# A change to a kernel

A Trainium2 kernel in raw Bass. Each change is traced through the code before it is run; then its result is given, and at the end why.

## The inputs

The reference program's inputs, by name, type and shape:

~~~text
x: float32 [6250, 96]
src: int32 [100000]
dst: int32 [100000]
edge_attr_4: float32 [100000, 4]
L0_gnn_W: float32 [96, 96]
L0_gnn_b: float32 [96]
L1_gnn_W_node: float32 [96, 96]
L1_gnn_b_node: float32 [96]
L1_gnn_g_node: float32 [96]
L1_gnn_beta_node: float32 [96]
L1_gnn_W_edge: float32 [4, 96]
L1_gnn_b_edge: float32 [96]
L1_gnn_g_edge: float32 [96]
L1_gnn_beta_edge: float32 [96]
L1_gnn_W_msg: float32 [288, 96]
L1_gnn_b_msg: float32 [96]
L1_gnn_g_msg: float32 [96]
L1_gnn_beta_msg: float32 [96]
L2_gnn_Wl1: float32 [96, 96]
L2_gnn_bl1: float32 [96]
L2_gnn_Wr1: float32 [96, 96]
L2_gnn_Wl2: float32 [96, 96]
L2_gnn_bl2: float32 [96]
L2_gnn_Wr2: float32 [96, 96]
L3_gnn_W1l: float32 [96, 96]
L3_gnn_b1: float32 [96]
L3_gnn_W1r: float32 [96, 96]
L3_gnn_W2l: float32 [96, 96]
L3_gnn_b2: float32 [96]
L3_gnn_W2r: float32 [96, 96]
~~~

## The kernel

This version passes the check below. Parts that the changes do not touch are left out, as marked.

~~~python
import math
from contextlib import ExitStack
import numpy as np
import concourse.bass as bass
from concourse import mybir
P = 128
F = 96
CH = 4
TE = CH * P
RING = 4
GT = 7
GC = GT * P
EDGE_DIM = 4
MSG_EPS = 1e-7
EPS = 1e-5
BIG = 1e38
HC = 8
PARTS = 3
AK = PARTS * PARTS * EDGE_DIM
SLOTS = 4
REPEAT = 1024
NOW = CH - 1
MATRICES = ["W0", "W_node", "W_src", "W_dst", "W_ef"]
BIAS = {"W0": 0}
CONVS = 4
COLUMNS = ["b_node", "g_node", "beta_node", "b_edge", "g_edge", "beta_edge", "b_msg", "g_msg", "beta_msg"]
SOFT, MESSAGE = range(2)
PASSES = [SOFT, MESSAGE]
def joints(n_edges):
    return math.ceil(edge_tiles(n_edges) / P)
def edge_tiles(n_edges):
    return RING * math.ceil(n_edges / (TE * RING))
def node_tiles(n_nodes):
    return GT * math.ceil(n_nodes / (P * GT))
def wait(eng, semaphore, value):
    if not (isinstance(value, int) and value <= 0):
        eng.wait_ge(semaphore, value)
class Chain:
    def __init__(self, eng, semaphore):
        self.eng, self.semaphore, self.base, self.n = eng, semaphore, 0, 0
    def do(self, instruction):
        self.n += 1
        instruction.then_inc(self.semaphore, 1)
        self.eng.wait_ge(self.semaphore, self.base + self.n)
def build(nc, n_edges, x_in, src_in, dst_cols_in, dst_before_in, dst_seq_in, src_cols_in, node_cols_in, next_row_in,
# ... lines 46 to 48 left out
    ALU = mybir.AluOpType
    ACT = mybir.ActivationFunctionType
    X = mybir.AxisListType.X
    n_nodes = x_in.shape[0]
    ET = edge_tiles(n_edges)
    EI = ET // RING
    EP = ET * TE
    NT = node_tiles(n_nodes)
    NG = NT // GT
    NP = NT * P
    FULL = n_nodes // P
    REST = n_nodes - FULL * P
    SEQ = EP // P
    CN = EP // P
    CB = math.ceil(CN / P)
    HI = CN // HC // 2
    EXT = joints(n_edges)
    KB = NT + EXT
    JOBS = EXT + NT
    assert n_nodes < NP and EXT == 2 and TE <= 2048 and JOBS == 51 and SLOTS == 4
    PARTS_F = PARTS * F
    SCATTERS = math.ceil(n_edges / P)
    ctx = ExitStack()
    with ctx:
        def sb(name, shape, t=f32):
            return ctx.enter_context(nc.sbuf_tensor(name, shape, t))
        def dram(name, shape, t=f32):
            return nc.dram_tensor(name, shape, t, kind="Internal").ap()
        def sem(name):
            return ctx.enter_context(nc.semaphore(name))
        def ring_sems(name):
            return [sem(f"{name}{s}") for s in range(RING)]
        def sems(suffix, names):
            return {n: sem(f"{n}_{suffix}") for n in names.split()}
# ... lines 83 to 88 left out
        CELLS = JOBS * P * KB * P
# ... lines 90 to 99 left out
        def node_rows(table, g):
            return table.rearrange("(k p) f -> p k f", p=P)[:, bass.ds(g * GT, GT), :]
# ... lines 102 to 104 left out
        W = {n: sb(f"m_{n}", [F, F]) for n in MATRICES if n not in BIAS}
# ... lines 106 to 119 left out
        def of_group(t, g):
            return t[:, bass.ds(g * GT, GT)]
# ... lines 122 to 124 left out
        def parts_of(tensor):
            used = [0]
            def part(parts, width):
                used[0] += width
                assert used[0] <= tensor.shape[1], (used[0], tensor.shape)
                return tensor[0:parts, used[0] - width:used[0]]
            return part
# ... lines 132 to 137 left out
        idx_src = [sb(f"idx_src{h}", [P, 2 * CH], i32) for h in range(RING // 2)]
        ranks = sb("ranks", [P, RING, TE], i8)
        flags = sb("flags", [F, RING, TE], i8)
        attr = sb("attr", [AK, RING, TE], bf16)
# ... lines 142 to 145 left out
        parts_of_y = [t[:, 0:KB * PARTS_F // 2].bitcast(bf16).rearrange("p (b c f) -> p b c f", c=PARTS, f=F)
                      for t in (early, second)]
        soft = parts_of(second)
        max_ring = soft(F, 1 + RING * TE)
        decay = soft(F, 2 * TE).rearrange("p (b e) -> p b e", b=2)
        weight = soft(F, 2 * TE).rearrange("p (b e) -> p b e", b=2)
        weighted = soft(F, 2 * TE).rearrange("p (b e) -> p b e", b=2)
        message = parts_of(second)
        h_ring = message(F, 2 * TE).rearrange("p (b e) -> p b e", b=2)
        msg_ring = message(F, RING * TE).rearrange("p (b e) -> p b e", b=RING)
        rank_hot = message(P, 2 * TE).rearrange("p (b e) -> p b e", b=2)
        keys = message(P, RING * TE).rearrange("p (b e) -> p b e", b=RING)
        same = message(P, CH * TE // 2).bitcast(bf16).rearrange("p (c e) -> p c e", c=CH)
        nodes = parts_of(second)
        grp, xg, res, sq, ng, dg = [nodes(P, GT * F).rearrange("p (k f) -> p k f", f=F) for _ in range(6)]
        fa, fx = nodes(F + 1, GC), nodes(F, GC)
        first = parts_of(area)
        seq_now, seq_before, seq_int, bits = [first(P, SEQ).bitcast(i32) for _ in range(4)]
        before_int, started = first(P, CN).bitcast(i32), first(1, CN)
# ... lines 165 to 182 left out
        key_rows = cells(P, CB * P).rearrange("p (b n) -> p b n", n=P)
        next_row, next_cols = sb("next_row", [P, ET], i32), sb("next_cols", [P, EXT], i32)
        joint_row, joint_block = sb("joint_row", [P, ET]), sb("joint_block", [P, EXT])
        joint_low, joint_tile = sb("joint_low", [P, EXT], i32), sb("joint_tile", [P, EXT], i32)
        joint_at, joint_cell = sb("joint_at", [P, EXT]), sb("joint_cell", [P, EXT], i32)
# ... lines 188 to 197 left out
        weigh = sb("weigh", [P, TE + (CH - 1) * P], bf16)
        early_cols = slice(0, (CH - 1) * P)
        own_cols = slice((CH - 1) * P, CH * P)
        iota_p, node_number = sb("iota_p", [P, 1]), sb("node_number", [P, NT])
        rank8 = setup(P, CB * P // 4).bitcast(i8).rearrange("p (b n) -> p b n", n=P)
        others, all_with = sb("others", [P, NT]), sb("all_with", [P, 1])
# ... lines 204 to 207 left out
        total, below = sb("total", [P, NT]), sb("below", [P, NT])
        ef_sum, ef_sq = sb("ef_sum", [F, ET]), sb("ef_sq", [F, ET])
        mg_sum, mg_sq = sb("mg_sum", [F, ET]), sb("mg_sq", [F, ET])
        nd_sum, nd_sq = sb("nd_sum", [F, NG]), sb("nd_sq", [F, NG])
        mu, var, tmp = sb("mu", [F, 1]), sb("var", [F, 1]), sb("tmp", [F, 1])
        s_ef, t_ef = sb("s_ef", [F, 1]), sb("t_ef", [F, 1])
        s_nd, t_nd = sb("s_nd", [F, 1]), sb("t_nd", [F, 1])
        s_mg, t_mg = sb("s_mg", [F, 1]), sb("t_mg", [F, 1])
        msg_bias = sb("msg_bias", [F, 1])
        diag_s, diag_t = sb("diag_s", [F, F]), sb("diag_t", [F, F])
        s_row, t_row = sb("s_row", [P, F]), sb("t_row", [P, F])
# ... lines 219 to 222 left out
        centre, root_of = sb("centre", [P, 2, 2]), sb("root_of", [P, 2])
        layer_out = sb("layer_out", [P, 2, F])
        turned_in = sb("turned_in", [F + 1, 2, P])
        floor_of, above = sb("floor_of", [F, 2, P]), sb("above", [F, 2, P])
        spare = sb("spare", [P, 2])
        rest1, rest2 = sb("rest1", [P, F]), sb("rest2", [P, F])
        ps = ctx.enter_context(nc.psum_tensor("ps", [P, 8, 512], f32))
        def bank(b, parts=P, width=512):
            return ps[0:parts, b, 0:width]
        def node_major(b):
            return ps[:, b:b + 2, :].rearrange("p b (k n) -> p (b k) n", n=P)
        def feature_major(b):
            return ps[0:F, b:b + 2, :].rearrange("p b n -> p (b n)")[:, 0:GC]
        weights_landed, x_landed = sem("weights_landed"), sem("x_landed")
        cols_landed, seq_landed = sem("cols_landed"), sem("seq_landed")
        pool_step, consts_made = sem("pool_step"), sem("consts_made")
        dve_step = sem("dve_step")
        flag_made = sem("flag_made")
        attr_in_landed, attr_split, w_split = sem("attr_in_landed"), sem("attr_split"), sem("w_split")
        setup_stored = sem("setup_stored")
        WEIGHTS = len(MATRICES) + len(BIAS) + CONVS + len(COLUMNS)
        SETUP_STORES = 2 + 2 + 2 * PARTS * PARTS + CB
        ranks_summed, ranks_made = sem("ranks_summed"), sem("ranks_made")
        starts_made = sem("starts_made")
        hot_made, hot_used, deg_counted, deg_made, prefix_summed = (
            sem("hot_made"), sem("hot_used"), sem("deg_counted"), sem("deg_made"), sem("prefix_summed"))
        index_made, relu_made = sem("index_made"), sem("relu_made")
        ef_coefs_made, ef_bias_summed, msg_bias_made = sem("ef_coefs_made"), sem("ef_bias_summed"), sem("msg_bias_made")
        diags_made, rows_spread = sem("diags_made"), sem("rows_spread")
        idx_landed, flags_landed, attr_landed, ranks_landed = [
            [sem(f"{name}{h}") for h in range(RING // 2)]
            for name in ("idx_landed", "flags_landed", "attr_landed", "ranks_landed")]
        src_gathered = ring_sems("src_gathered")
        window_landed = ring_sems("window_landed")
        sums_stored = ring_sems("sums_stored")
        ends_landed = [sem(f"ends_landed{b}") for b in range(2)]
        ends_ready = sem("ends_ready")
        var_summed, rooted = sem("var_summed"), sem("rooted")
        coef_var_made, coef_rooted = sem("coef_var_made"), sem("coef_rooted")
        gathers_begun = sem("gathers_begun")
        EDGE = "turned summed back copied"
        edge = [sems(f"e{p}", EDGE + {SOFT: " hid hrelu squared maxed scored parted expd weighed wrapped",
                                      MESSAGE: " hid hrelu squared relued placed counted"}[kind])
                for p, kind in enumerate(PASSES)]
        node = [sems(f"n{p}", "copied mixed normed kept taken"
                     + {SOFT: " prepared turned turned2 copied2 src_made src_kept dst_made dst_kept dst_stored stored nh_made"
                              " nh_kept nh_squared"}.get(kind, ""))
                for p, kind in enumerate(PASSES)]
        cells_in_landed, cells_made, joint_cells_made = sem("cells_in_landed"), sem("cells_made"), sem("joint_cells_made")
        keys_turned, keys_kept, keys_stored = sem("keys_turned"), sem("keys_kept"), sem("keys_stored")
        keys_landed = [sem(f"keys_landed{h}") for h in range(RING // 2)]
        zeros_made, adj_cleared, marked, redirected, adj_made = (
            sem("zeros_made"), sem("adj_cleared"), sem("marked"), sem("redirected"), sem("adj_made"))
        scatters_begun, last_redirected = sem("scatters_begun"), sem("last_redirected")
        elsewhere_made = sem("elsewhere_made")
        slot_landed = [sem(f"slot_landed{s}") for s in range(SLOTS)]
        out_landed = [sem(f"out_landed{b}") for b in range(2)]
        conv = sems("conv", "summed_up reduced extended joined posted turned evicted projected zkept split kept centred rooted"
                            " floored expd")
        def two_back(base, k):
            return base + (max(k - 1, 0) if isinstance(k, int) else k - 1)
        def over_tiles(eng, lead, lag=None):
            lead(0, 0)
            for s in range(RING):
                lead((s + 1) // RING, (s + 1) % RING)
                if lag:
                    lag(0, s)
            with eng.Fori(1, EI - 1) as u:
                for s in range(RING):
                    lead(u + (s + 1) // RING, (s + 1) % RING)
                    if lag:
                        lag(u, s)
            for s in range(RING):
                if s + 1 < RING:
                    lead(EI - 1, s + 1)
                if lag:
                    lag(EI - 1, s)
        def tile_before(step, u, s):
            if s:
                step(u, s - 1)
            elif not isinstance(u, int) or u:
                step(u - 1, RING - 1)
# ... lines 305 to 325 left out
        def group_before(step, g):
            if not isinstance(g, int) or g:
                step(g - 1)
# ... lines 329 to 344 left out
        def wait_for_tables(eng, p):
            if PASSES[p] == MESSAGE:
                eng.wait_ge(node[p - 1]["stored"], 16 * NG)
                eng.wait_ge(node[p - 1]["dst_stored"], 16 * NT)
        def norms_before(p):
            return NG * p
        def nothing(*where):
            pass
        block = ctx.enter_context(nc.Block())
        @block.sync
        def _(sp):
# ... lines 356 to 370 left out
            for k, n in enumerate(COLUMNS):
                sp.dma_start(col[n][:, :], columns_in[k, :, :]).then_inc(weights_landed, 16)
            sp.dma_start(next_row[:, :], next_row_in.to_broadcast([P, ET])).then_inc(cells_in_landed, 16)
            sp.dma_start(next_cols[:, :], next_cols_in).then_inc(cells_in_landed, 16)
            sp.wait_ge(attr_split, 1)
# ... lines 376 to 401 left out
            def clear(tile, h):
                sp.dma_start(adj_halves[bass.ds(tile, 1), :, h, :].rearrange("a p c -> (a p) c"), zeros)\
                  .then_inc(adj_cleared, 16)
# ... lines 405 to 411 left out
            for p, kind in enumerate(PASSES):
# ... lines 413 to 415 left out
                def load(u, h):
# ... lines 417 to 429 left out
                    if kind == MESSAGE:
                        wait(sp, e["counted"], t + 2 - RING)
                        sp.dma_start(keys[:, s:s + 2, :].rearrange("p s e -> p (s e)"),
                                     keys_t[one, :].to_broadcast([P, 2 * TE])).then_inc(keys_landed[h], 16)
                    wait(sp, e["summed"], t + 2 - RING)
                    sp.dma_start(flags[:, s:s + 2, :].rearrange("p s e -> p (s e)"),
                                 flag_t[p][one, :].to_broadcast([F, 2 * TE])).then_inc(flags_landed[h], 16)
                    if kind == SOFT:
                        clear(u, h)
                    else:
                        wait(sp, e["turned"], t + 2 - RING)
                        sp.dma_start(ranks[:, s:s + 2, :].rearrange("p s e -> p (s e)"),
                                     ranks_t[one, :].to_broadcast([P, 2 * TE])).then_inc(ranks_landed[h], 16)
                        for c in range(2 * CH):
                            sp.dma_start(dst_rows[:, s + c // CH, c % CH, :], dst_table[bass.ds(firsts[c], P), :])\
# ... lines 445 to 450 left out
                def store(g):
                    sp.wait_ge(n["src_kept"], g + 1)
                    sp.dma_start(node_rows(src_table, g), xg).then_inc(n["stored"], 16)
# ... lines 454 to 464 left out
                def fill(j, lane, nth):
                    if isinstance(j, int) and j < SLOTS:
                        wait(sp, conv["summed_up"], q * JOBS - (JOBS - 1 - lane) % SLOTS if q else 0)
                    else:
                        sp.wait_ge(conv["summed_up"], j + (q * JOBS - SLOTS + 1))
                    joint = isinstance(j, int) and j < EXT
                    at = NT + j if joint else j - EXT
                    width = NT if joint else KB
                    tile = adj[at, :, 0:width * P] if isinstance(at, int) else \
                        adj[bass.ds(at, 1), :, :].rearrange("a p c -> (a p) c")
                    sp.dma_start(slots[:, lane, 0:width, :].rearrange("p b n -> p (b n)"), tile).then_inc(slot_landed[lane], 16)
# ... lines 476 to 479 left out
        def _(pool):
# ... lines 481 to 496 left out
            def iota(t, pattern, step):
                return nc.gpsimd.iota(t, pattern=pattern, base=0, channel_multiplier=step,
                                      allow_small_or_imprecise_dtypes=True)
# ... lines 500 to 520 left out
            for p, kind in enumerate(PASSES):
# ... lines 522 to 526 left out
                def gather(u, s):
                    use, t = p * EI + u, u * RING + s
                    wait(pool, idx_landed[s // 2], (use + 1) * 16)
                    wait(pool, e["turned"], t - RING + 1)
                    pool.sem_inc(gathers_begun, 1)
                    for c in range(CH):
                        pool.indirect_dma_start(out=src_rows[:, s, c, :], out_offset=None, in_=gather_table[p],
                                                in_offset=bass.IndirectOffsetOnAxis(ap=idx_src[s // 2][:, s % 2 * CH + c:s % 2 * CH + c + 1], axis=0))\
                            .then_inc(src_gathered[s], 16)
                def scatter(u, s):
                    wait(pool, redirected, u * RING + s + 1)
                    pool.sem_inc(scatters_begun, 1)
                    for c in range(NOW):
                        if isinstance(u, int) and (u * RING + s) * CH + c >= SCATTERS:
                            return
                        pool.indirect_dma_start(
                            out=adj_all, out_offset=bass.IndirectOffsetOnAxis(ap=cell_ring[:, s, c:c + 1], axis=0),
                            in_=copies_ring[:, s, c:c + 1], in_offset=None).then_inc(adj_made, 16)
                def scatter_of_two_before(u, s):
                    if s >= 2:
                        scatter(u, s - 2)
                    elif not isinstance(u, int) or u:
                        scatter(u - 1, RING + s - 2)
# ... lines 550 to 561 left out
                def ends_of(g):
                    groups = p * len(range(g % 2, NG, 2)) + g // 2 + 1
                    pool.wait_ge(ends_landed[g % 2], 16 * GT * groups)
                    pool.sem_inc(ends_ready, 1)
# ... lines 566 to 594 left out
        def _(pe):
# ... lines 596 to 605 left out
            def count(number, b, start=False, stop=False):
                pe.wait_ge(hot_made, number + 1)
                for c in range(HC):
                    last = nc.tensor.matmul(bank(0, P, NT), hot_lo[:, b, :, c], hot_hi[:, b, :, c],
                                            start=start and c == 0, stop=stop and c == HC - 1)
                return last
# ... lines 612 to 627 left out
            for p, kind in enumerate(PASSES):
                e, n = edge[p], node[p]
                def project(u, s):
                    t = u * RING + s
                    wait(pe, attr_landed[s // 2], (p * EI + u + 1) * 16)
                    wait(pe, e["hrelu"], t - 1)
                    nc.tensor.matmul(bank(6 + s % 2, F), w_edge_parts[:, :], attr[:, s, :], start=True, stop=True)\
                      .then_inc(e["hid"], 1)
                def turn(u, s):
                    t = u * RING + s
                    wait(pe, src_gathered[s], (p * EI + u + 1) * 16 * CH)
                    wait(pe, e["weighed"] if kind == SOFT else e["summed"], t - 1)
                    for c in range(CH):
                        last = nc.tensor.transpose(ps[0:F, s % 2, c * P:(c + 1) * P], src_rows[:, s, c, :], ident[:, :])
                    last.then_inc(e["turned"], 1)
                def score(u, s):
                    t = u * RING + s
                    wait(pe, e["hrelu"], t + 1)
                    wait(pe, e["relued"], t - 1)
                    nc.tensor.matmul(bank(s % 2, F), w_ef_scaled[:, :], h_ring[:, s % 2, :], start=True, stop=False)
                    wait(pe, src_gathered[s], (p * EI + u + 1) * 16 * CH)
                    wait(pe, window_landed[s], (u + 1) * 16 * CH)
                    wait(pe, e["placed"], t + 1)
                    for c in range(CH):
                        at = slice(c * P, (c + 1) * P)
                        nc.tensor.matmul(ps[0:F, s % 2, at], src_rows[:, s, c, :], ident[:, :], start=False, stop=False)
                        last = nc.tensor.matmul(ps[0:F, s % 2, at], dst_rows[:, s, c, :], rank_hot[:, s % 2, at],
                                                start=False, stop=c == CH - 1)
                    last.then_inc(e["turned"], 1)
                def turn_back(u, s):
                    t = u * RING + s
                    wait(pe, e["summed"], t + 1)
                    wait(pe, e["copied"], t - 1)
                    for r, b in ((sum_ring, 2), (num_ring, 4))[0:2 if kind == SOFT else 1]:
                        for c in range(CH):
                            last = nc.tensor.transpose(ps[:, b + s % 2, c * F:(c + 1) * F],
                                                       r[:, (s * CH + c) * P:(s * CH + c + 1) * P], ident[0:F, 0:F])
                    last.then_inc(e["back"], 1)
                def turn_and_project(u, s):
                    turn(u, s)
                    project(u, s)
                def score_and_turn_back(u, s):
                    score(u, s)
                    tile_before(turn_back, u, s)
                if kind == SOFT:
                    over_tiles(pe, turn_and_project, lambda u, s: tile_before(turn_back, u, s))
                    turn_back(EI - 1, RING - 1)
                elif kind == MESSAGE:
                    pe.wait_ge(ef_coefs_made, 1)
                    nc.tensor.matmul(bank(2, F, 1), W["W_ef"][:, :], t_ef[:, :], start=True, stop=True)\
                      .then_inc(ef_bias_summed, 1)
                    over_tiles(pe, project, score_and_turn_back)
                    turn_back(EI - 1, RING - 1)
                    pe.wait_ge(diags_made, 1)
                    pe.wait_ge(e["copied"], ET)
                    nc.tensor.matmul(bank(2, P, F), ones[0:F, :], diag_s[:, :], start=True, stop=True)
                    nc.tensor.matmul(bank(3, P, F), ones[0:F, :], diag_t[:, :], start=True, stop=True)\
                      .then_inc(rows_spread, 1)
                if kind == SOFT:
                    pe.wait_ge(cells_made, 1)
                    pe.wait_ge(e["hrelu"], ET)
                    for b in range(CB):
                        m = min(P, CN - b * P)
# ... lines 691 to 695 left out
                def turn_nodes(g):
                    wait(pe, n["copied"], g)
                    wait(pe, n["nh_kept"], g - 1)
                    wait(pe, n["prepared"], g + 1)
                    for k in range(GT):
                        last = nc.tensor.transpose(feature_major(0)[:, k * P:(k + 1) * P], grp[:, k, :], ident[:, :])
                    last.then_inc(n["turned"], 1)
                def mix(g):
                    pe.wait_ge(n["copied"], g + 1)
                    wait(pe, taken, g)
                    for k in range(GT):
                        last = nc.tensor.matmul(node_major(4)[:, k, 0:F], fa[:, k * P:(k + 1) * P], W["W0"][:, :],
                                                start=True, stop=True)
                    last.then_inc(n["mixed"], 1)
# ... lines 710 to 730 left out
                def turn_features(g):
                    pe.wait_ge(n["copied"], g + 1)
                    wait(pe, taken, g)
                    for k in range(GT):
                        last = nc.tensor.transpose(node_major(4)[:, k, 0:F], fx[:, k * P:(k + 1) * P], ident[0:F, 0:F])
                    last.then_inc(n["mixed"], 1)
# ... lines 737 to 740 left out
            def turn_into(q, k, b, source):
                wait(pe, conv["evicted"], two_back(q * NT, k))
                nc.tensor.transpose(bank(2 + b, F, P), source, ident[:, :]).then_inc(conv["turned"], 1)
            def project_into(q, k, b):
                pe.wait_ge(conv["evicted"], k + (q * NT + 1))
                wait(pe, conv["split"], two_back(q * NT, k))
                wait(pe, conv["zkept"], two_back(q * NT, k))
                nc.tensor.matmul(bank(4 + b, P, 2 * F), turned_in[:, b, :], w_conv[q][:, :], start=True, stop=True)\
                  .then_inc(conv["projected"], 1)
# ... lines 750 to 785 left out
        def _(act):
            act.wait_ge(consts_made, 2)
            act.wait_ge(weights_landed, 16 * WEIGHTS)
            def coef_root(number):
                act.wait_ge(coef_var_made, number)
                nc.scalar.activation(var[:, :], var[:, :], ACT.Sqrt, bias=eps[0:F, :]).then_inc(coef_rooted, 1)
            for p, kind in enumerate(PASSES):
                e, n = edge[p], node[p]
                wait_for_tables(act, p)
                def valid_edges(u, s):
                    return max(0, min(TE, n_edges - (u * RING + s) * TE)) if isinstance(u, int) else TE
                def relu_and_stats(o, i, bias, total, squares, t, v, done, squared):
                    wait(act, squared, t)
                    if v < TE:
                        last = nc.scalar.activation(o[:, v:TE], i[:, v:TE], ACT.Relu, bias=bias)
                    if v:
                        last = nc.scalar.activation(o[:, 0:v], i[:, 0:v], ACT.Relu, bias=bias, accum_out=total[:, bass.ds(t, 1)])
                    last.then_inc(done, 1)
                    act.wait_ge(done, t + 1)
                    if v:
                        nc.scalar.activation(dump[:, 0:v], o[:, 0:v], ACT.Square, accum_out=squares[:, bass.ds(t, 1)])\
                          .then_inc(squared, 1)
                    else:
                        act.sem_inc(squared, 1)
# ... lines 810 to 826 left out
                def soften(u, s):
                    t = u * RING + s
                    wait(act, e["hid"], t + 1)
                    relu_and_stats(relu_dump, bank(6 + s % 2, F), col["b_edge"][:, :], ef_sum, ef_sq, t, valid_edges(u, s),
                                   e["hrelu"], e["squared"])
                    wait(act, e["scored"], t + 1)
                    rise, rose, sank = weight[:, s % 2, :], decay[:, s % 2, :], weight[:, s % 2, :]
# ... lines 834 to 839 left out
                def relu_features(u, s):
                    t = u * RING + s
                    wait(act, e["hid"], t + 1)
                    wait(act, e["turned"], t - 1)
                    nc.scalar.activation(h_ring[:, s % 2, :], bank(6 + s % 2, F), ACT.Relu, bias=col["b_edge"][:, :])\
                      .then_inc(e["hrelu"], 1)
                def relu_message(u, s):
                    t = u * RING + s
                    wait(act, e["turned"], t + 1)
                    wait(act, e["summed"], t - RING + 1)
                    relu_and_stats(msg_ring[:, s, :], bank(s % 2, F), msg_bias[:, :], mg_sum, mg_sq, t, valid_edges(u, s),
                                   e["relued"], e["squared"])
                    tile_before(copy_back, u, s)
                if kind == SOFT:
                    over_tiles(act, soften, lambda u, s: tile_before(copy_back, u, s))
                    copy_back(EI - 1, RING - 1)
                elif kind == MESSAGE:
                    coef_root(1)
                    coef_root(2)
                    act.wait_ge(msg_bias_made, 1)
# ... lines 860 to 862 left out
                def root(g):
                    act.wait_ge(var_summed, norms_before(p) + g + 1)
                    nc.scalar.activation(rstd[:, :], rstd[:, :], ACT.Sqrt, bias=eps[:, :], scale=1.0 / F)\
                      .then_inc(rooted, 1)
                def keep(g):
                    act.wait_ge(n["normed"], g + 1)
                    nc.scalar.activation(of_group(x_sb, g), ng, ACT.Copy).then_inc(n["kept"], 1)
                def root_and_keep(g):
                    root(g)
                    keep(g)
                def copy_turned(g):
                    wait(act, n["mixed"], g)
                    act.wait_ge(n["turned"], g + 1)
                    nc.scalar.activation(fa[0:F, :], feature_major(0), ACT.Copy).then_inc(n["copied"], 1)
                def copy_result(g):
                    act.wait_ge(n["turned2"], g + 1)
                    wait(act, n["dst_made"], g)
                    nc.scalar.activation(fx, feature_major(2), ACT.Copy).then_inc(n["copied2"], 1)
                def keep_sources(g):
                    act.wait_ge(n["src_made"], g + 1)
                    wait(act, n["stored"], g * 16)
                    nc.scalar.activation(xg, node_major(6)[:, 0:GT, 0:F], ACT.Copy).then_inc(n["src_kept"], 1)
                def node_features(g):
                    act.wait_ge(n["nh_made"], g + 1)
                    v = min(GC, n_nodes - g * GC) if isinstance(g, int) else GC
                    nf = node_feat[:, bass.ds(g * GC, GC)]
                    if v < GC:
                        nc.scalar.activation(nf[:, v:GC], feature_major(0)[:, v:GC], ACT.Relu, bias=col["b_node"][:, :])
                    nc.scalar.activation(nf[:, 0:v], feature_major(0)[:, 0:v], ACT.Relu, bias=col["b_node"][:, :],
                                         accum_out=nd_sum[:, bass.ds(g, 1)]).then_inc(n["nh_kept"], 1)
                    act.wait_ge(n["nh_kept"], g + 1)
                    nc.scalar.activation(dump[:, 0:v], nf[:, 0:v], ACT.Square, accum_out=nd_sq[:, bass.ds(g, 1)])\
                      .then_inc(n["nh_squared"], 1)
                def root_and_features(g):
                    group_before(copy_result, g)
                    root(g)
                    group_before(keep_sources, g)
                    keep(g)
                    group_before(node_features, g)
                def norm_features(g):
                    wait(act, n["mixed"], g)
                    nc.scalar.activation(fx, node_feat[:, bass.ds(g * GC, GC)], ACT.Identity, bias=t_nd[:, :], scale=s_nd[:, :])\
                      .then_inc(n["copied"], 1)
# ... lines 906 to 911 left out
            def evict_into(q, k, b):
                act.wait_ge(conv["turned"], k + (q * NT + 1))
                wait(act, conv["projected"], two_back(q * NT, k))
                nc.scalar.activation(turned_in[0:F, b, :], bank(2 + b, F, P), ACT.Relu if q == 1 else ACT.Copy)\
                  .then_inc(conv["evicted"], 1)
            def keep_z(q, k, b):
                act.wait_ge(conv["split"], k + (q * NT + 1))
                nc.scalar.activation(z_sb[:, bass.ds(k, 1), :].rearrange("p a f -> p (a f)"), bank(4 + b, P, 2 * F)[:, F:2 * F],
                                     ACT.Copy).then_inc(conv["zkept"], 1)
# ... lines 921 to 951 left out
        def _(dve):
            v = nc.vector
            chain = Chain(dve, dve_step)
            def every(t, g):
                return of_group(t, g).unsqueeze(2).to_broadcast([P, GT, F])
            def by_feature(r):
                return r[:, :].unsqueeze(1).to_broadcast([P, GT, F])
# ... lines 959 to 965 left out
            def hot(i, b, number):
                wait(dve, hot_used, number - 1)
                at = bass.ds(i * 2 * HC + b * HC, HC)
                v.tensor_tensor(hot_hi[:, b, :, :], cols_hi[:, at].unsqueeze(1).to_broadcast([P, NT, HC]),
                                iota_hi[:, :, :], ALU.is_equal)
                v.tensor_tensor(hot_lo[:, b, :, :], cols_lo[:, at].unsqueeze(1).to_broadcast([P, P, HC]),
                                iota_lo[:, :, :], ALU.is_equal).then_inc(hot_made, 1)
            for b in range(2):
                hot(0, b, b)
# ... lines 975 to 979 left out
            dve.wait_ge(seq_landed, 32)
            v.tensor_tensor(flag8[:, 0, :], seq_now, seq_before, ALU.is_equal).then_inc(flag_made, 1)
            dve.wait_ge(flag_made, 1)
            v.tensor_scalar(flag8[:, 1, :], flag8[:, 0, :], 2.0, -1.0, ALU.mult, ALU.add).then_inc(flag_made, 1)
# ... lines 984 to 1074 left out
            def norm_coefs(number, total, squares, count, g, beta, s, t):
                chain.do(v.reduce_sum(mu[:, :], total, axis=X))
                chain.do(v.reduce_sum(var[:, :], squares, axis=X))
                chain.do(v.tensor_scalar(mu[:, :], mu[:, :], 1.0 / count, None, ALU.mult))
                chain.do(v.tensor_tensor(tmp[:, :], mu[:, :], mu[:, :], ALU.mult))
                chain.do(v.scalar_tensor_tensor(var[:, :], var[:, :], 1.0 / count, tmp[:, :], ALU.mult, ALU.subtract))
                v.tensor_scalar(var[:, :], var[:, :], 0.0, None, ALU.max).then_inc(coef_var_made, 1)
                dve.wait_ge(coef_rooted, number)
                chain.do(v.reciprocal(var[:, :], var[:, :]))
                chain.do(v.tensor_tensor(s[:, :], g[:, :], var[:, :], ALU.mult))
                chain.do(v.tensor_tensor(tmp[:, :], s[:, :], mu[:, :], ALU.mult))
                chain.do(v.tensor_tensor(t[:, :], beta[:, :], tmp[:, :], ALU.subtract))
            for p, kind in enumerate(PASSES):
                e, n = edge[p], node[p]
                wait_for_tables(dve, p)
                def start_from_zero():
                    at = RING * TE - 1
                    chain.do(v.memset(sum_ring[:, at:at + 1], 0.0))
                    if kind == SOFT:
                        chain.do(v.memset(num_ring[:, at:at + 1], 0.0))
                        chain.do(v.memset(max_ring[:, 0:1], 0.0))
                def last_of(r, s):
                    at = s * TE - 1 if s else RING * TE - 1
                    return r[:, at:at + 1]
                def slot(r, s):
                    return r[:, s * TE:(s + 1) * TE]
                def place(u, s):
                    t = u * RING + s
                    wait(dve, ranks_landed[s // 2], (u + 1) * 16)
                    wait(dve, e["turned"], t - 1)
                    v.tensor_scalar(rank_hot[:, s % 2, :], ranks[:, s, :], iota_p[:, :], None, ALU.is_equal)\
                     .then_inc(e["placed"], 1)
                def count_copies(u, s):
                    t = u * RING + s
                    wait(dve, keys_landed[s // 2], (u + 1) * 16)
                    wait(dve, e["counted"], t)
                    for c in range(CH):
                        around = weigh[:, (CH - 1 - c) * P:(CH - 1 - c) * P + TE]
                        last = v.scalar_tensor_tensor(same[:, c, :], keys[:, s, :], key[:, bass.ds(t * CH + c, 1)].bitcast(f32),
                                                      around, ALU.is_equal, ALU.mult,
                                                      accum_out=copies[:, bass.ds(t * CH + c, 1)])
                    last.then_inc(e["counted"], 1)
                def redirect(u, s):
                    t = u * RING + s
                    dve.wait_ge(e["counted"], t + 1)
                    wait(dve, adj_made, (t - RING + 1) * (16 * NOW))
                    counted = copies[:, bass.ds(t * CH, NOW)]
                    v.tensor_scalar(is_repeat[:, s, :], counted, float(REPEAT), None, ALU.is_ge)
                    v.tensor_scalar(cell_ring[:, s, :], cell[:, bass.ds(t * CH, NOW)], 0, None, ALU.bitwise_or)\
                     .then_inc(marked, 1)
                    dve.wait_ge(marked, t + 1)
                    v.tensor_scalar(copies_ring[:, s, :], counted, float(REPEAT), None, ALU.min)
                    v.copy_predicated(cell_ring[:, s, :], is_repeat[:, s, :], elsewhere[:, s, :])\
                     .then_inc(redirected, 1)
                def place_and_count(u, s):
                    place(u, s)
                    count_copies(u, s)
                def scan_and_redirect(u, s):
                    scan(u, s)
                    redirect(u, s)
                def scan(u, s):
                    t = u * RING + s
                    wait(dve, e["relued"] if kind == MESSAGE else e["turned"], t + 1)
                    wait(dve, flags_landed[s // 2], (p * EI + u + 1) * 16)
                    wait(dve, e["back"], t - RING + 1)
                    wait(dve, e["summed"], t)
                    v.tensor_tensor_scan(out=slot(sum_ring, s), data0=flags[:, s, :],
                                         data1=msg_ring[:, s, :] if kind == MESSAGE else bank(s % 2, F),
                                         initial=last_of(sum_ring, s), op0=ALU.mult, op1=ALU.add).then_inc(e["summed"], 1)
                def running_max(u, s):
                    t, b = u * RING + s, s % 2
                    wait(dve, e["turned"], t + 1)
                    wait(dve, flags_landed[s // 2], (p * EI + u + 1) * 16)
                    if s == 0 and not (isinstance(u, int) and u == 0):
                        v.tensor_copy(max_ring[:, 0:1], max_ring[:, RING * TE:RING * TE + 1]).then_inc(e["wrapped"], 1)
                        dve.wait_ge(e["wrapped"], u)
                    now = max_ring[:, 1 + s * TE:1 + (s + 1) * TE]
                    v.tensor_tensor_scan(out=now, data0=flags[:, s, :], data1=bank(b, F),
                                         initial=max_ring[:, s * TE:s * TE + 1], op0=ALU.mult, op1=ALU.max)\
                     .then_inc(e["maxed"], 1)
                    dve.wait_ge(e["maxed"], 2 * t + 1)
                    v.scalar_tensor_tensor(decay[:, b, :], flags[:, s, :], BIG, max_ring[:, s * TE:(s + 1) * TE],
                                           ALU.mult, ALU.min).then_inc(e["maxed"], 1)
                    dve.wait_ge(e["maxed"], 2 * t + 2)
                    v.tensor_tensor(weight[:, b, :], bank(b, F), decay[:, b, :], ALU.subtract).then_inc(e["scored"], 1)
                def soft_scan(u, s):
                    t, b = u * RING + s, s % 2
                    dve.wait_ge(e["expd"], t + 1)
                    v.tensor_tensor(weighted[:, b, :], weight[:, b, :], bank(b, F), ALU.mult).then_inc(e["weighed"], 1)
                    wait(dve, e["back"], t - RING + 1)
                    wait(dve, e["summed"], t)
                    v.tensor_tensor_scan(out=slot(sum_ring, s), data0=decay[:, b, :], data1=weight[:, b, :],
                                         initial=last_of(sum_ring, s), op0=ALU.mult, op1=ALU.add)
                    dve.wait_ge(e["weighed"], t + 1)
                    v.tensor_tensor_scan(out=slot(num_ring, s), data0=decay[:, b, :], data1=weighted[:, b, :],
                                         initial=last_of(num_ring, s), op0=ALU.mult, op1=ALU.add).then_inc(e["summed"], 1)
                if kind == MESSAGE:
                    dve.wait_ge(edge[0]["squared"], ET)
                    norm_coefs(1, ef_sum[:, :], ef_sq[:, :], n_edges, col["g_edge"], col["beta_edge"], s_ef, t_ef)
                    v.tensor_scalar(w_ef_scaled[:, :], W["W_ef"][:, :], s_ef[:, :], None, ALU.mult).then_inc(ef_coefs_made, 1)
                    dve.wait_ge(node[0]["nh_squared"], NG)
                    norm_coefs(2, nd_sum[:, :], nd_sq[:, :], n_nodes, col["g_node"], col["beta_node"], s_nd, t_nd)
                    dve.wait_ge(ef_bias_summed, 1)
                    v.tensor_tensor(msg_bias[:, :], bank(2, F, 1), col["b_msg"][:, :], ALU.add).then_inc(msg_bias_made, 1)
                start_from_zero()
                if kind == SOFT:
                    over_tiles(dve, running_max, soft_scan)
                elif kind == MESSAGE:
                    over_tiles(dve, place_and_count, scan_and_redirect)
                    dve.wait_ge(elsewhere_made, 1)
                    last_of_tiles = lambda t: t.rearrange("p (t c) -> p t c", c=CH)[:, :, NOW]
                    chain.do(v.tensor_scalar(is_last_repeat[:, :], last_of_tiles(copies), float(REPEAT), None, ALU.is_ge))
                    v.tensor_scalar(copies_last[:, :], last_of_tiles(copies), float(REPEAT), None, ALU.min)\
                     .then_inc(last_redirected, 1)
                    v.copy_predicated(last_of_tiles(cell), is_last_repeat[:, :], elsewhere_last[:, :])\
# ... lines 1190 to 1192 left out
                else:
                    chain.do(v.memset(turned_in[F:F + 1, :, :], 1.0))
                    dve.wait_ge(e["squared"], ET)
                    norm_coefs(3, mg_sum[:, :], mg_sq[:, :], n_edges, col["g_msg"], col["beta_msg"], s_mg, t_mg)
                    v.tensor_scalar(diag_s[:, :], ident[0:F, 0:F], s_mg[:, :], None, ALU.mult)
                    v.tensor_scalar(diag_t[:, :], ident[0:F, 0:F], t_mg[:, :], None, ALU.mult).then_inc(diags_made, 1)
# ... lines 1199 to 1201 left out
                mixed = node_major(4)[:, 0:GT, 0:F]
                if kind != MESSAGE:
                    chain.do(v.memset(fa[F:F + 1, :], 1.0))
                def result_free(g):
                    wait(dve, n["kept"], g)
                    if kind == SOFT:
                        wait(dve, n["turned2"], g)
                def layer_norm(g):
                    chain.do(v.reduce_sum(mean[:, :], res, axis=X))
                    chain.do(v.tensor_scalar(mean[:, :], mean[:, :], 1.0 / F, None, ALU.mult))
                    chain.do(v.tensor_tensor(res, res, mean[:, :].unsqueeze(2).to_broadcast([P, GT, F]), ALU.subtract))
                    chain.do(v.tensor_tensor(sq, res, res, ALU.mult))
                    v.reduce_sum(rstd[:, :], sq, axis=X).then_inc(var_summed, 1)
                    dve.wait_ge(rooted, norms_before(p) + g + 1)
                    chain.do(v.reciprocal(rstd[:, :], rstd[:, :]))
                    result_free(g)
                    v.tensor_tensor(ng, res, rstd[:, :].unsqueeze(2).to_broadcast([P, GT, F]), ALU.mult)\
                     .then_inc(n["normed"], 1)
                def soft_prepare(g):
                    dve.wait_ge(ends_ready, p * NG + g + 1)
                    e_g = ends[:, bass.ds(g * GT, GT), :]
                    sum_g, num_g = e_g[:, :, 0:F], e_g[:, :, F:2 * F]
                    chain.do(v.reciprocal(sum_g, sum_g))
                    chain.do(v.tensor_tensor(num_g, num_g, sum_g, ALU.mult))
                    chain.do(v.tensor_tensor(num_g, num_g, every(has, g), ALU.mult))
                    wait(dve, n["turned"], g)
                    v.tensor_tensor(grp, num_g, of_group(x_sb, g), ALU.add).then_inc(n["prepared"], 1)
                def add_and_norm(g):
                    dve.wait_ge(n["mixed"], g + 1)
                    wait(dve, n["normed"], g)
                    v.tensor_tensor(res, mixed, of_group(x_sb, g), ALU.add).then_inc(n["taken"], 1)
                    dve.wait_ge(n["taken"], g + 1)
                    layer_norm(g)
                def keep_destinations(g):
                    dve.wait_ge(n["dst_made"], g + 1)
                    wait(dve, n["dst_stored"], g * 16 * GT)
                    v.tensor_copy(dg, node_major(6)[:, 0:GT, 0:F]).then_inc(n["dst_kept"], 1)
                def join(g):
                    dve.wait_ge(ends_ready, p * NG + g + 1)
                    wait(dve, n["normed"], g)
                    chain.do(v.tensor_tensor(res, ends[:, bass.ds(g * GT, GT), 0:F], every(has, g), ALU.mult))
                    chain.do(v.tensor_tensor(res, res, by_feature(s_row), ALU.mult))
                    chain.do(v.tensor_tensor(sq, every(deg, g), by_feature(t_row), ALU.mult))
                    chain.do(v.tensor_tensor(res, res, sq, ALU.add))
                    chain.do(v.tensor_tensor(res, res, of_group(x_sb, g), ALU.add))
                    dve.wait_ge(n["mixed"], g + 1)
                    v.tensor_tensor(res, res, mixed, ALU.add).then_inc(n["taken"], 1)
                    dve.wait_ge(n["taken"], g + 1)
                    layer_norm(g)
# ... lines 1251 to 1254 left out
            def split(source, y, done, count):
                first, second_part, third = [y[:, c, :] for c in range(PARTS)]
                chain.do(v.tensor_copy(first, source))
                chain.do(v.tensor_tensor(rest1[:, :], source, first, ALU.subtract))
                chain.do(v.tensor_copy(second_part, rest1[:, :]))
                chain.do(v.tensor_tensor(rest2[:, :], rest1[:, :], second_part, ALU.subtract))
                v.tensor_copy(third, rest2[:, :]).then_inc(done, 1)
                dve.wait_ge(done, count)
            def split_into(q, k, b):
                dve.wait_ge(conv["projected"], k + (q * NT + 1))
                split(bank(4 + b, P, F), parts_of_y[q % 2][:, bass.ds(k, 1), :, :].rearrange("p a c f -> p (a c) f"),
                      conv["split"], k + (q * NT + 1))
            for k in range(NT):
                split_into(0, k, k % 2)
            for q in range(CONVS):
                def finish(j, lane, nth):
# ... lines 1271 to 1280 left out
                    if q < CONVS - 1:
                        wait(dve, conv["turned"], two_back((q + 1) * NT, k))
                    if q == 1:
                        wait(dve, conv["kept"], k - 1)
                    if q == CONVS - 1:
                        if isinstance(k, int) and k < 2:
                            dve.wait_ge(conv["turned"], (q + 1) * NT)
                        else:
                            dve.wait_ge(out_landed[b], nth * 32 - (16 if b == lane else 0))
# ... lines 1290 to 1305 left out
                    if q == 2:
                        dve.wait_ge(conv["turned"], k + ((q + 1) * NT + 1))
                        wait(dve, conv["evicted"], two_back((q + 1) * NT, k))
                        v.tensor_scalar(floor_of[:, b, :], bank(2 + b, F, P), 0.0, None, ALU.min).then_inc(conv["floored"], 1)
# ... lines 1310 to 1316 left out
def kernel(**inputs):
# ... lines 1318 to 1321 left out
    def padded(v, fill):
        return np.concatenate([v, np.full((ep - n_edges,), fill, v.dtype)])
    def by_pair(v):
        return np.ascontiguousarray(v.reshape(-1, 2 * CH, P).transpose(0, 2, 1))
# ... lines 1326 to 1338 left out
    arrays = {
# ... lines 1340 to 1350 left out
        "w_edge_dram": np.tile(a["L1_gnn_W_edge"], (PARTS * PARTS, 1)),
# ... lines 1352 to 1357 left out
    args = [nc.dram_tensor(n, v.shape, mybir.dt.from_np(v.dtype), kind="ExternalInput").ap() for n, v in arrays.items()]
    out = nc.dram_tensor("out_dram", a["x"].shape, mybir.dt.float32, kind="ExternalOutput").ap()
# ... lines 1360 to 1362 left out
~~~

## The check

Each version is built for the chip and then run in the instruction-level simulator with its race detector on. The run must end, and the outputs must be finite and agree with the reference within bounds. A version can fail by a data race, a semaphore race, a deadlock, NaN or inf, wrong values, a read of memory that it has not written, or a refusal by the build. The simulator fills memory that was never written with NaN and refuses most reads of bytes that still belong to an earlier tile. The race detector takes semaphore waits and drains, with what follows from them, as order. Queue order serves between TensorE's matmuls and transposes, except in the row-tile case below; on another engine it does not order a compute instruction's write after an earlier compute instruction's read, whatever the distance. It also counts as data races, when nothing orders them, two engines on one PSUM bank and 32-partition quadrant, reads included; two matmuls from different row tiles of one tiling mode into one bank and quadrant; and two Pool instructions in which different Q7 cores both read or both write the same 16 partitions, the cores being counted from each operand's start partition. A wait on an engine's compute instruction covers its earlier compute instructions. Most reads of SBUF or PSUM bytes last written under another tensor's name are refused, padding included.

## Change 1, to the kernel above

~~~diff
--- before.py
+++ after.py
@@ -152,7 +152,6 @@
         weighted = soft(F, 2 * TE).rearrange("p (b e) -> p b e", b=2)
         message = parts_of(second)
         h_ring = message(F, 2 * TE).rearrange("p (b e) -> p b e", b=2)
-        msg_ring = message(F, RING * TE).rearrange("p (b e) -> p b e", b=RING)
         rank_hot = message(P, 2 * TE).rearrange("p (b e) -> p b e", b=2)
         keys = message(P, RING * TE).rearrange("p (b e) -> p b e", b=RING)
         same = message(P, CH * TE // 2).bitcast(bf16).rearrange("p (c e) -> p c e", c=CH)
@@ -229,6 +228,9 @@
         ps = ctx.enter_context(nc.psum_tensor("ps", [P, 8, 512], f32))
         def bank(b, parts=P, width=512):
             return ps[0:parts, b, 0:width]
+        ROW_NUMBERS, WEIGHTS_BANK = 4, 5
+        weigh_words = bank(WEIGHTS_BANK, P, (TE + (CH - 1) * P) // 2)
+        weigh_ps = weigh_words.bitcast(bf16)
         def node_major(b):
             return ps[:, b:b + 2, :].rearrange("p b (k n) -> p (b k) n", n=P)
         def feature_major(b):
@@ -273,6 +275,7 @@
         keys_landed = [sem(f"keys_landed{h}") for h in range(RING // 2)]
         zeros_made, adj_cleared, marked, redirected, adj_made = (
             sem("zeros_made"), sem("adj_cleared"), sem("marked"), sem("redirected"), sem("adj_made"))
+        constants_kept = sem("constants_kept")
         scatters_begun, last_redirected = sem("scatters_begun"), sem("last_redirected")
         elsewhere_made = sem("elsewhere_made")
         slot_landed = [sem(f"slot_landed{s}") for s in range(SLOTS)]
@@ -643,7 +646,8 @@
                 def score(u, s):
                     t = u * RING + s
                     wait(pe, e["hrelu"], t + 1)
-                    wait(pe, e["relued"], t - 1)
+                    wait(pe, e["summed"], t - 1)
+                    wait(pe, e["squared"], t - 1)
                     nc.tensor.matmul(bank(s % 2, F), w_ef_scaled[:, :], h_ring[:, s % 2, :], start=True, stop=False)
                     wait(pe, src_gathered[s], (p * EI + u + 1) * 16 * CH)
                     wait(pe, window_landed[s], (u + 1) * 16 * CH)
@@ -678,6 +682,7 @@
                       .then_inc(ef_bias_summed, 1)
                     over_tiles(pe, project, score_and_turn_back)
                     turn_back(EI - 1, RING - 1)
+                    pe.wait_ge(e["counted"], ET)
                     pe.wait_ge(diags_made, 1)
                     pe.wait_ge(e["copied"], ET)
                     nc.tensor.matmul(bank(2, P, F), ones[0:F, :], diag_s[:, :], start=True, stop=True)
@@ -846,8 +851,7 @@
                 def relu_message(u, s):
                     t = u * RING + s
                     wait(act, e["turned"], t + 1)
-                    wait(act, e["summed"], t - RING + 1)
-                    relu_and_stats(msg_ring[:, s, :], bank(s % 2, F), msg_bias[:, :], mg_sum, mg_sq, t, valid_edges(u, s),
+                    relu_and_stats(bank(s % 2, F), bank(s % 2, F), msg_bias[:, :], mg_sum, mg_sq, t, valid_edges(u, s),
                                    e["relued"], e["squared"])
                     tile_before(copy_back, u, s)
                 if kind == SOFT:
@@ -1102,14 +1106,14 @@
                     t = u * RING + s
                     wait(dve, ranks_landed[s // 2], (u + 1) * 16)
                     wait(dve, e["turned"], t - 1)
-                    v.tensor_scalar(rank_hot[:, s % 2, :], ranks[:, s, :], iota_p[:, :], None, ALU.is_equal)\
+                    v.tensor_tensor(rank_hot[:, s % 2, :], ranks[:, s, :], bank(ROW_NUMBERS), ALU.is_equal)\
                      .then_inc(e["placed"], 1)
                 def count_copies(u, s):
                     t = u * RING + s
                     wait(dve, keys_landed[s // 2], (u + 1) * 16)
                     wait(dve, e["counted"], t)
                     for c in range(CH):
-                        around = weigh[:, (CH - 1 - c) * P:(CH - 1 - c) * P + TE]
+                        around = weigh_ps[:, (CH - 1 - c) * P:(CH - 1 - c) * P + TE]
                         last = v.scalar_tensor_tensor(same[:, c, :], keys[:, s, :], key[:, bass.ds(t * CH + c, 1)].bitcast(f32),
                                                       around, ALU.is_equal, ALU.mult,
                                                       accum_out=copies[:, bass.ds(t * CH + c, 1)])
@@ -1139,7 +1143,7 @@
                     wait(dve, e["back"], t - RING + 1)
                     wait(dve, e["summed"], t)
                     v.tensor_tensor_scan(out=slot(sum_ring, s), data0=flags[:, s, :],
-                                         data1=msg_ring[:, s, :] if kind == MESSAGE else bank(s % 2, F),
+                                         data1=bank(s % 2, F),
                                          initial=last_of(sum_ring, s), op0=ALU.mult, op1=ALU.add).then_inc(e["summed"], 1)
                 def running_max(u, s):
                     t, b = u * RING + s, s % 2
@@ -1177,6 +1181,10 @@
                     dve.wait_ge(ef_bias_summed, 1)
                     v.tensor_tensor(msg_bias[:, :], bank(2, F, 1), col["b_msg"][:, :], ALU.add).then_inc(msg_bias_made, 1)
                 start_from_zero()
+                if kind == MESSAGE:
+                    v.tensor_copy(bank(ROW_NUMBERS), iota_p[:, :].to_broadcast([P, TE])).then_inc(constants_kept, 1)
+                    v.tensor_copy(weigh_words, weigh[:, :].bitcast(f32)).then_inc(constants_kept, 1)
+                    dve.wait_ge(constants_kept, 2)
                 if kind == SOFT:
                     over_tiles(dve, running_max, soft_scan)
                 elif kind == MESSAGE:
~~~

### Trace

1. The hunks, in order.
 - `msg_ring` is removed from the `message` carving of `second`; `rank_hot`, `keys` and `same` move down by 4*512 = 2048 words.
 - `ROW_NUMBERS` = bank 4 and `WEIGHTS_BANK` = bank 5 are named, with `weigh_words` [128, 448] f32 and its bf16 view `weigh_ps` [128, 896].
 - Semaphore `constants_kept` is added.
 - `score`: the wait on `relued` becomes waits on `summed` and `squared`, each at t - 1.
 - PE waits `counted` >= ET after the last `turn_back`.
 - `relu_message`: the `summed` wait goes, and the output becomes `bank(s % 2, F)`, in place.
 - `place`: `tensor_scalar` with `iota_p` becomes `tensor_tensor` with bank 4.
 - `count_copies`: `around` comes from bank 5.
 - `scan`: data1 is `bank(s % 2, F)` in both passes.
 - Two DVE copies fill banks 4 and 5 before the MESSAGE tiles, followed by a wait for 2.

2. Carving of `second`. New word ranges: `h_ring` 0-1024, `rank_hot` 1024-2048, `keys` 2048-4096, `same` 4096-5120. The SBUF need shrinks. The node views are six of 672 words (0-4032), `fa` 4032-4928, `fx` 4928-5824. Do the first `keys` loads overwrite live pass-0 node data (`sq`, `ng`, `dg`, `fa`)? SP's waits at the start of a pass fall in left-out lines. ACT's and DVE's `wait_for_tables` requires `stored` 16*NG and `dst_stored` 16*NT, which follow the last `keep` on ACT, `dg`'s store and the last `copy_turned`. No printed line shows a fault here. At the far end, `norm_features` writes `fx` 4928-5824, which meets `same` 4096-5120. The printed `copy_back` call for the last tile precedes it on ACT; its body is left out, and its data come from `turn_back`, which waits `summed` of the last tile. The last scan follows the last `count_copies` on DVE, so that dependency supplies the order.

3. Size and legality of banks 4 and 5. `weigh` has 512 + 384 = 896 bf16 = 448 words = 1792 bytes, inside a 2 KiB bank. The copies write f32, a 4-byte dtype. The Trainium skill's PSUM page makes 4-byte writes the legal kind and lets VectorE read any dtype at element alignment, so bf16 reads at element offsets 384, 256, 128 and 0 are legal. c = 0 covers 384-896 and c = 3 covers 0-512. Both fit.

4. Number of PSUM inputs per DVE instruction. `place` reads `ranks` (SBUF) and bank 4. `count_copies` reads `keys` (SBUF), a pointer scalar in `key` (SBUF) and bank 5. `scan` reads `flags` (SBUF) and one bank, with `initial` in SBUF. Each has a single PSUM tensor input, so none meets the two-input limit.

5. Who else uses banks 4 and 5 during MESSAGE? `project` uses 6 + s%2, `score` uses s%2, and `turn_back` with `[0:1]` uses only 2 + s%2. The pass-0 `mixed` results in 4-5 were read by DVE's own `add_and_norm`, which waits `taken` g + 1. Pass-1 `turn_features` writes node_major(4) after `pe.wait_ge(e["counted"], ET)`. The last `counted` is behind every `place`, and a wait on an engine's compute instruction covers its earlier compute instructions. The constants are written by DVE, and `dve.wait_ge(constants_kept, 2)` precedes the first `place`. That closes on the printed lines.

6. PE reuse of banks 0 and 1. For t = 2 (bank 0), `score` waits `summed` >= 1 and `squared` >= 1, so the scan and the Square of tile 0 are done. For t = 5, both waits are 4, which covers tile 3 in bank 1. Tile t - 2 is released by both readers in every trip. Could this deadlock? scan(t-2) needs `relued` t-1, `back` t-5 and its flags. DVE issues place(t-1) before scan(t-2), and place(t-1) needs `turned` t-2, already given by score(t-3). The order advances, with no cycle.

7. ACT in bank 0 or 1. For t = 0, `relu_message` waits `turned` >= 1. The Relu reads and rewrites bank 0, partitions 0-95, and increments `relued` to 1. `act.wait_ge(done, t + 1)` then passes, and the next instruction is
`nc.scalar.activation(dump[:, 0:v], o[:, 0:v], ACT.Square, accum_out=...)`, with `o` now `bank(0, F)`. ACT therefore reads PSUM bank 0 a second time, after `relued` has been raised. Before the change, `o` was `msg_ring` in SBUF and this read touched no bank.

8. DVE on the same bank. `scan` waits `wait(dve, e["relued"] if kind == MESSAGE else e["turned"], t + 1)`, then `flags_landed`, `back` at t - 3 and `summed` at t, and reads `bank(s % 2, F)`. Is there any wait on `squared` at t + 1 before it? At t = 0, the DVE line ahead of it is place_and_count(0, 0), then place_and_count(0, 1), whose `place` waits `turned` >= 0 and whose count waits `keys_landed` and `counted`. None concerns `squared`. DVE's only MESSAGE wait on `squared` of this pass is `dve.wait_ge(e["squared"], ET)`, after all tiles.

9. Does another chain order the two? Square(0) raises `squared`, which PE's `score` reads for t = 2. `turned` 3 therefore follows Square(0), but scan(0) needs only `relued` 1. In the other direction, does Square(0) wait for scan(0)? ACT waits `done` >= 1 only, and the old `summed` wait, which concerned an earlier ring use anyway, is gone. A middle trip, t = 10 on bank 0, behaves the same: ACT waits `relued` 11 for the Square and DVE waits `relued` 11 for the scan; both are released by the same increment. Where v = 0 the Square would be skipped, but tile 0 has v = 512.

10. Is read against read a fault? Both touch bank 0, partitions 0-95, so quadrants 0 to 2. The Trainium skill's PSUM page says a ScalarE read together with a VectorE read of one bank and quadrant raises a collision, and the check counts reads too. Step 9 shows no order between them, so the pair is a bank conflict in the first MESSAGE tile.

11. Remaining places. `score` no longer waits on `relued`, but `squared` >= t - 1 implies it. The `iota_p` broadcast yields the same per-partition number as the old pointer scalar. `weigh` is moved f32 to f32, then read as bf16. No failure earlier than tile 0 of MESSAGE appears in the printed lines.

12. Weighing. The constants in banks 4 and 5, the operands and the PE release of banks 0 and 1 hold up. The unguarded pair is ACT's Square and DVE's scan, both released by `relued` t + 1 and both reading bank t%2. It is present on every tile with valid edges and does not depend on left-out lines. The forecast is a data race through a PSUM bank conflict.

Verdict before the run: it fails with a data race (chance of passing: 4 in 100).

### Result

The version failed with a data race.

~~~text
PsumBankConflict: PSUM bank conflict (core 0): DVE READ(ps) and the earlier Activation READ(ps) both use PSUM bank 0, partitions 0-31, and nothing orders them: the earlier instruction is Activation instruction #1821 and engine DVE is only synchronized with Activation instructions through #1820.
Prior Instruction I-7699 : ACT Activation wait:S[relued_e1]>=1 out=[dt.float32@dump_set:[[896, 96], [1, 512]], dt.float32@mg_sq_set:[[196, 96], [1, 1]]] in=[dt.float32@ps_set:[[4096, 96], [1, 512]], 0, 1, 0] func=ActivationFunctionType.Square  update:S[squared_e1]++1
Current Instruction I-9405 : DVE TensorScalarPtr wait:S[flags_landed0]>=800 out=[dt.float32@area_set+1536:[[13056, 96], [1, 512]]] in=[dt.int8@flags_set:[[2048, 96], [1, 512]], dt.float32@area_set+3583:[[13056, 96], [1, 1]], dt.float32@ps_set:[[4096, 96], [1, 512]]] op0=AluOpType.mult reverse0=False op1=AluOpType.add reverse1=False apply_transpose=False is_tensor_scalar_addr=False is_scalar_tensor_tensor=True is_tensor_tensor_scan=True negate_second_output=False  update:S[summed_e1]++1
~~~

## Trying a fix

Steps 7 to 9 found it: Activation #1821, the Square gated by `relued_e1` >= 1, and the DVE scan both read bank 0, and DVE knows ACT only through #1820, the Relu. The scan must instead wait for the `squared` increment of its own tile.

~~~diff
--- before.py
+++ after.py
@@ -1139,5 +1139,5 @@
                 def scan(u, s):
                     t = u * RING + s
-                    wait(dve, e["relued"] if kind == MESSAGE else e["turned"], t + 1)
+                    wait(dve, e["squared"] if kind == MESSAGE else e["turned"], t + 1)
                     wait(dve, flags_landed[s // 2], (p * EI + u + 1) * 16)
                     wait(dve, e["back"], t - RING + 1)
~~~

`squared` t + 1 comes after the tile's Relu and Square, and where v = 0 `act.sem_inc` would raise it too, after `relued`. ACT needs nothing from the same tile's scan to get there, so no cycle arises, and PE already holds tile t + 2 back for both readers. What remains is risk that the first fault hid: the moved `keys` region, later users of banks 4 and 5 in left-out lines, and bf16 pairs copied as f32. These look sound and leave a moderate doubt. Chance of passing: 80 in 100.

The patched version passed the check.

The run confirms that waiting for the tile's own `squared` cures the race, with no more order than the shared bank needs. It does not test other orders, and the patched version was not run on a chip. Given up is the overlap of a tile's Square with its scan; the change is kept whole. The try named `keys` and the left-out users of banks 4 and 5 as risks; no fault showed there.

## Why change 1 failed

Before the change the `relued` wait was sound, because Square and scan both read `msg_ring` in SBUF, where no bank is shared.

The deciding rule, reads included, stands in the check and in the Trainium skill's PSUM page: ScalarE and VectorE reads of one bank and quadrant that overlap in time raise `PSUM_COLLISION` and mostly return wrong data. On a chip the two reads would be exposed to that whenever they overlap; this version was not run on a chip.

The trace in hindsight. Steps 7 to 10 decided it and hold.

Two sentences of step 2 are false. One says that the SBUF need shrinks. Only the `message` carving does, from 7168 to 5120 words; `parts_of_y` takes `KB * PARTS_F // 2` = 51 * 288 / 2 = 7344 words of `second` before and after. The other calls the last tile's `copy_back` call printed. The printed `copy_back(EI - 1, RING - 1)` stands under `SOFT`. For `MESSAGE` the printed code shows only `tile_before(copy_back, u, s)` in `relu_message`, which reaches the last tile but one; a call for the last tile could only stand in the left-out lines 860 to 862. The order of `fx` after `same` does not need that call: DVE issues the last `count_copies` before the scan of the last tile but one as well, and that tile's `copy_back` call is printed. It still rests on the left-out body of `copy_back`.

The carving, the 1792-byte bank 5 constant, the release of tile t - 2 at PE and the padding condition recount correctly. Step 2 leaned on the left-out SP waits and the left-out body of `copy_back`, and said so. The patched version keeps the constants in banks 4 and 5, the smaller carving and the PE waits, and its pass settles those doubts for the simulator only.

To carry over. When an intermediate moves from SBUF into a PSUM bank, list every later access to it on each engine, reads included. Check that any two accesses by different engines to one bank and quadrant are ordered, in one direction or the other. A semaphore raised after the write orders each reader after the write, but not two readers on different engines against each other.
